# First version of a raw-Bass cross-attention kernel: head pairs, streamed context, split-float32r scores, unshifted softmax, output projection, residual and layer norm

A Trainium2 kernel in raw Bass, reviewed for correctness before it was run.

## The reference

~~~python
import numpy as np
import jax
import jax.numpy as jnp
def _softmax(x, axis=-1):
    return jax.nn.softmax(x, axis=axis)
def _gelu(x):
    return jax.nn.gelu(x, approximate=True)
def _silu(x):
    return jax.nn.silu(x)
def _sigmoid(x):
    return jax.nn.sigmoid(x)
def _layernorm(x, axis=-1, eps=1e-05):
    m = jnp.mean(x, axis=axis, keepdims=True)
    v = jnp.var(x, axis=axis, keepdims=True)
    return (x - m) / jnp.sqrt(v + eps)
def _scatter_add(tgt, idx, src, axis=0):
    return tgt.at[idx].add(src)
def _segment_sum(src, seg, n):
    return jax.ops.segment_sum(src, seg, n)
kernel_name = 'mk_xattn_seq_d1_seqx_r8_5d478d'
def setup_inputs(seed: int=0):
    np.random.seed(seed)
    _w = jnp.asarray
    def _rec_inputs():
        import jax
        import jax.numpy as jnp
        _rk = jax.random.key(seed)
        x = -0.0002928 + 1 * jax.random.normal(jax.random.fold_in(_rk, 1), (1, 1024, 128), jnp.float32)
        _lenS = 1024 - jax.random.randint(jax.random.fold_in(_rk, 7), (1,), 0, max(1, 1024 // 4) + 1, jnp.int32)
        _lenS2 = 6404 - jax.random.randint(jax.random.fold_in(_rk, 8), (1,), 0, max(1, 6404 // 4) + 1, jnp.int32)
        _ctx_1024P = jax.random.normal(jax.random.fold_in(_rk, 11), (1, 16, 128), jnp.float32)
        _ctx_1024c = jax.random.dirichlet(jax.random.fold_in(_rk, 511), 0.3 * jnp.ones((16,), jnp.float32), (1, 6404))
        _ctx_1024t = jnp.einsum('bsk,bkd->bsd', _ctx_1024c, _ctx_1024P)
        _ctx_1024t = _ctx_1024t * jax.lax.rsqrt(jnp.mean(jnp.square(_ctx_1024t)) + 1e-12) * 0.953939
        ctx_1024 = -1.39393e-06 + 0.999914 * (_ctx_1024t + 0.3 * jax.random.normal(jax.random.fold_in(_rk, 611), (1, 6404, 128), jnp.float32))
        return (x, ctx_1024)
    x, ctx_1024 = _rec_inputs()
    def _L0_xattn_setup():
        import jax, jax.numpy as jnp
        import numpy as np
        N_HEADS, D_MODEL, D_K, D_V = (16, 128, 64, 64)
        B, S = (2, 256)
        key = jax.random.key(seed)
        k = jax.random.split(key, 7)
        s = 1.0 / np.sqrt(D_MODEL)
        return {'input_Q': jax.random.normal(k[0], (B, S, D_MODEL), jnp.float32), 'input_K': jax.random.normal(k[1], (B, S, D_MODEL), jnp.float32), 'input_V': jax.random.normal(k[2], (B, S, D_MODEL), jnp.float32), 'W_Q': jax.random.normal(k[3], (D_MODEL, N_HEADS * D_K), jnp.float32) * s, 'W_K': jax.random.normal(k[4], (D_MODEL, N_HEADS * D_K), jnp.float32) * s, 'W_V': jax.random.normal(k[5], (D_MODEL, N_HEADS * D_V), jnp.float32) * s, 'W_O': jax.random.normal(k[6], (N_HEADS * D_V, D_MODEL), jnp.float32) * s}
    _L0_xattn_all = _L0_xattn_setup()
    _L0_xattn_in = {k: v for k, v in _L0_xattn_all.items() if k in ('W_Q', 'W_K', 'W_V', 'W_O')}
    del _L0_xattn_all
    return {'x': x, 'ctx_1024': ctx_1024, 'L0_xattn_W_Q': _L0_xattn_in['W_Q'], 'L0_xattn_W_K': _L0_xattn_in['W_K'], 'L0_xattn_W_V': _L0_xattn_in['W_V'], 'L0_xattn_W_O': _L0_xattn_in['W_O']}
def reference(x, ctx_1024, L0_xattn_W_Q, L0_xattn_W_K, L0_xattn_W_V, L0_xattn_W_O):
    import jax
    import jax.numpy as jnp
    def _L0_xattn_ref(input_Q, input_K, input_V, W_Q, W_K, W_V, W_O):
        import jax, jax.numpy as jnp
        import numpy as np
        N_HEADS, D_MODEL, D_K, D_V = (16, 128, 64, 64)
        B, S = (2, 256)
        b = input_Q.shape[0]
        Q = (input_Q @ W_Q).reshape(b, -1, N_HEADS, D_K).transpose(0, 2, 1, 3)
        K = (input_K @ W_K).reshape(b, -1, N_HEADS, D_K).transpose(0, 2, 1, 3)
        V = (input_V @ W_V).reshape(b, -1, N_HEADS, D_V).transpose(0, 2, 1, 3)
        scores = jnp.einsum('bhqd,bhkd->bhqk', Q, K) / np.sqrt(D_K)
        attn = jax.nn.softmax(scores, axis=-1)
        context = jnp.einsum('bhqk,bhkd->bhqd', attn, V)
        context = context.transpose(0, 2, 1, 3).reshape(b, -1, N_HEADS * D_V)
        out = context @ W_O + input_Q
        mu = jnp.mean(out, axis=-1, keepdims=True)
        var = jnp.var(out, axis=-1, keepdims=True)
        return (out - mu) / jnp.sqrt(var + 1e-05)
    x = _L0_xattn_ref(x, ctx_1024, ctx_1024, L0_xattn_W_Q, L0_xattn_W_K, L0_xattn_W_V, L0_xattn_W_O)
    return x
_drawn_inputs = setup_inputs
def setup_inputs(seed=0):
    import zlib
    import numpy as np
    out = dict(_drawn_inputs(seed))
    spreads = {}
    factors = {}
    for name, (base, spread) in spreads.items():
        noise = np.random.default_rng([zlib.crc32(name.encode()), seed]).standard_normal(out[name].shape)
        drawn = base * np.exp(spread * noise) if base else spread * noise
        out[name] = jnp.asarray(drawn.astype(out[name].dtype))
    for name, factor in factors.items():
        out[name] = (out[name] * factor).astype(out[name].dtype)
    return out
~~~

## The kernel

A first version; none has passed the check yet.

The kernel computes 16-head cross-attention of 1024 queries over 6404 context rows, two heads at a time, then the output projection, residual and layer norm. Context blocks stream through a three-slot ring plus a tail slot, and K and V are projected on the fly. Scores use high and low float32r parts of Q and K, so that two fast matmuls give close to full float32 accuracy. Each engine runs its own loop nest under hand-written semaphores, and the next pair's projections overlap the end of the current pair.

~~~python
import concourse.bass as bass
from concourse import mybir
from contextlib import ExitStack
F32 = mybir.dt.float32
F32R = mybir.dt.float32r
I32 = mybir.dt.int32
ALU = mybir.AluOpType
ACT = mybir.ActivationFunctionType
AX = mybir.AxisListType
def cross_attention_kernel(nc: bass.Bass, xT: bass.AP, x: bass.AP, ctxT: bass.AP, w_q: bass.AP,
                           w_k: bass.AP, w_v: bass.AP, w_o: bass.AP, out: bass.AP):
    D, NQ = xT.shape
    NK = ctxT.shape[1]
    HD = w_q.shape[1]
    DH = 64
    PAIRS = HD // (2 * DH)
    SCALE = float(DH) ** -0.5
    P = 128
    QH = 512
    NQH = NQ // QH
    QT = NQ // P
    CHUNKS = -(-NK // P)
    LAST_KEYS = NK - (CHUNKS - 1) * P
    BLOCK = 4
    BK = BLOCK * P
    FULL_BLOCKS = NK // BK
    TAIL_KEYS = NK - FULL_BLOCKS * BK
    TAIL_COLS = (CHUNKS - FULL_BLOCKS * BLOCK) * P
    RING = 3
    TAIL_SLOT = RING
    RING_COLS = RING * BK + TAIL_COLS
    LOOP_STEPS = RING * BLOCK
    LOOPS = FULL_BLOCKS // RING - 1
    FIRST_STRAIGHT = 1 + LOOPS * LOOP_STEPS
    assert CHUNKS % RING == 0 and FULL_BLOCKS % RING == 0 and PAIRS % 2 == 0
    EPS = 1e-5
    SUM_MOST, SUM_LEAST = 1e20, 1e-20
    Q_STEPS = [FIRST_STRAIGHT, FIRST_STRAIGHT + 1, FIRST_STRAIGHT + 2, FIRST_STRAIGHT + 4]
    K_NEXT_STEP = 4 * FULL_BLOCKS
    def slot_of(b):
        return TAIL_SLOT if b == FULL_BLOCKS else b % RING
    def straight_uses(last):
        uses = []
        for c in range(CHUNKS):
            if c % BLOCK == 0 and c // BLOCK < FULL_BLOCKS:
                uses.append((c, ("k", c // BLOCK + 1)))
            if not last and c in Q_STEPS:
                uses.append((c, ("q", Q_STEPS.index(c))))
            if not last and c == K_NEXT_STEP:
                uses.append((c, ("k", 0)))
        return uses
    PRO_USES = 5
    PAIR_USES = len(straight_uses(False))
    NEXT_STEP_USE = {last: {c: (n, w) for n, (c, w) in enumerate(straight_uses(last))} for last in (False, True)}
    ctx = ExitStack()
    with ctx:
        def sb(name, shape, dt=F32):
            return ctx.enter_context(nc.sbuf_tensor(name, shape, dt))
        def pb(name, shape):
            return ctx.enter_context(nc.psum_tensor(name, shape, F32))
        def sem(name):
            return ctx.enter_context(nc.semaphore(name))
        xT_sb = sb("xT_sb", [P, NQ])
        x_sb = sb("x_sb", [P, QT, D])
        wo_sb = sb("wo_sb", [P, PAIRS, D])
        wq_dup = sb("wq_dup", [P, 2, 2, 2, DH])
        wk_sb = sb("wk_sb", [P, 2, 2 * DH])
        wv_sb = sb("wv_sb", [P, 2, 2 * DH])
        ctx_ring = sb("ctx_ring", [P, RING_COLS])
        k_parts = sb("k_parts", [P, 2, RING_COLS], F32R)
        q_parts = sb("q_parts", [P, 2, 2, 2, NQ], F32R)
        probs = sb("probs", [P, RING * 2 * NQ])
        v_ring = sb("v_ring", [P, RING, 2 * DH])
        sums = sb("sums", [P, 2, 2, NQ])
        o_raw = sb("o_raw", [P, NQ])
        inv_sum = sb("inv_sum", [P, NQ])
        limits = sb("limits", [P, 2, PAIRS * NQH])
        attn = sb("attn", [P, PAIRS, NQ])
        y = sb("y", [P, QT, D])
        stats = sb("stats", [P, QT, 6])
        mean_var = sb("mean_var", [P, QT, 2])
        inv_var = sb("inv_var", [P, QT])
        rstd = sb("rstd", [P, QT])
        ones = sb("ones", [P, DH])
        p_view = probs[:, :].rearrange("p (s h q) -> p s h q", s=RING, h=2)
        s_ps = pb("s_ps", [P, 2, NQ])
        o_ps = pb("o_ps", [P, NQ])
        kq_ps = pb("kq_ps", [P, QH])
        v_ps = pb("v_ps", [P, QH])
        den_ps = [kq_ps, v_ps]
        x_loaded = sem("x_loaded")
        xres_loaded = sem("xres_loaded")
        w_loaded = [sem(f"w_loaded{i}") for i in range(2)]
        ctx_loaded = [sem(f"ctx_loaded{i}") for i in range(RING + 1)]
        consts_ready = sem("consts_ready")
        kq_proj_done = sem("kq_proj_done")
        kq_high_ready = sem("kq_high_ready")
        kq_split = sem("kq_split")
        v_proj_done = sem("v_proj_done")
        v_ready = sem("v_ready")
        scores_ready = sem("scores_ready")
        probs_ready = sem("probs_ready")
        sums_done = sem("sums_done")
        pv_done = sem("pv_done")
        o_raw_ready = sem("o_raw_ready")
        den_done = sem("den_done")
        inv_ready = sem("inv_ready")
        limits_done = sem("limits_done")
        norm_done = sem("norm_done")
        y_done = sem("y_done")
        add_done = sem("add_done")
        ln_step = sem("ln_step")
        inv_var_ready = sem("inv_var_ready")
        rstd_ready = sem("rstd_ready")
        ln_done = sem("ln_done")
        stored = sem("stored")
        PV_CREDIT, SUM_CREDIT = RING, 2 * RING
        def use(pair, n):
            return PRO_USES + PAIR_USES * pair + n + 1
        def k_use(b, last):
            return [n for n, (_, w) in enumerate(straight_uses(last)) if w == ("k", b)][0]
        def run_pairs(eng, body):
            body(0, 0, True, False)
            with eng.Fori(0, PAIRS // 2 - 1) as i:
                for parity in (1, 0):
                    body(2 * i + (1 if parity else 2), parity, False, False)
            body(PAIRS - 1, 1, False, True)
        def run_steps(eng, step):
            step(0, 0, False)
            with eng.Fori(0, LOOPS) as j:
                for k in range(1, 1 + LOOP_STEPS):
                    step(LOOP_STEPS * j + k, k, True)
            for c in range(FIRST_STRAIGHT, CHUNKS):
                step(c, c, False)
        def cols_of(k, looped):
            b = k // BLOCK
            s = b % RING if looped else slot_of(b)
            return s * BK + (k % BLOCK) * P
        block = ctx.enter_context(nc.Block())
        @block.sync
        def _(sp):
            def load_w(pair, parity):
                cols = bass.ds(pair * 2 * DH, 2 * DH)
                src_q = w_q[:, cols].rearrange("p (h n) -> p h n", h=2)
                for copy in range(2):
                    sp.dma_start(wq_dup[:, parity, :, copy, :], src_q).then_inc(w_loaded[parity], 16)
                sp.dma_start(wk_sb[:, parity, :], w_k[:, cols]).then_inc(w_loaded[parity], 16)
                sp.dma_start(wv_sb[:, parity, :], w_v[:, cols]).then_inc(w_loaded[parity], 16)
            def load_ctx(b, s):
                n = TAIL_KEYS if s == TAIL_SLOT else BK
                sp.dma_start(ctx_ring[:, s * BK:s * BK + n],
                             ctxT[:, bass.ds(b * BK, n)]).then_inc(ctx_loaded[s], 16)
            load_w(0, 0)
            sp.dma_start(xT_sb[:, :], xT).then_inc(x_loaded, 16)
            for b in range(RING):
                load_ctx(b, b)
            load_w(1, 1)
            load_ctx(FULL_BLOCKS, TAIL_SLOT)
            sp.dma_start(x_sb[:, :, :], x.rearrange("(t p) d -> p t d", p=P)).then_inc(xres_loaded, 16)
            sp.dma_start(wo_sb[:, :, :], w_o.rearrange("(t p) d -> p t d", p=P)).then_inc(xres_loaded, 16)
            def rest_of_pair(pair, loop_eng):
                with loop_eng.Fori(1, FULL_BLOCKS // RING) as j:
                    for s in range(RING):
                        sp.wait_ge(v_proj_done, CHUNKS * pair + BLOCK * RING * j + (BLOCK * (s - RING) + BLOCK))
                        load_ctx(RING * j + s, s)
            rest_of_pair(0, sp)
            with sp.Fori(0, PAIRS // 2 - 1) as i:
                for parity in (1, 0):
                    pair = 2 * i + (1 if parity else 2)
                    for b in range(RING):
                        sp.wait_ge(v_proj_done, CHUNKS * pair - CHUNKS + BLOCK * (b + FULL_BLOCKS - RING + 1))
                        load_ctx(b, b)
                    sp.wait_ge(v_proj_done, CHUNKS * pair)
                    load_w(pair + 1, 1 - parity)
                    load_ctx(FULL_BLOCKS, TAIL_SLOT)
                    rest_of_pair(pair, sp)
            for b in range(RING):
                sp.wait_ge(v_proj_done, CHUNKS * (PAIRS - 2) + BLOCK * (b + FULL_BLOCKS - RING + 1))
                load_ctx(b, b)
            sp.wait_ge(v_proj_done, CHUNKS * (PAIRS - 1))
            load_ctx(FULL_BLOCKS, TAIL_SLOT)
            rest_of_pair(PAIRS - 1, sp)
            out_t = out.rearrange("(t p) d -> p t d", p=P)
            for h in range(2):
                sp.wait_ge(ln_done, (h + 1) * QT // 2)
                ts = slice(h * QT // 2, (h + 1) * QT // 2)
                sp.dma_start(out_t[:, ts, :], y[:, ts, :]).then_inc(stored, 16)
            sp.wait_ge(stored, 32)
        @block.gpsimd
        def _(pool):
            nc.gpsimd.memset(ctx_ring[:, RING * BK + TAIL_KEYS:RING_COLS], 0.0).then_inc(consts_ready, 1)
            nc.gpsimd.memset(ones[:, :], 1.0).then_inc(consts_ready, 1)
            def pair_end(pair, parity, first, last):
                for h in range(NQH):
                    q = slice(h * QH, (h + 1) * QH)
                    pool.wait_ge(inv_ready, NQH * pair + h + 1)
                    pool.wait_ge(o_raw_ready, NQH * pair + h + 1)
                    nc.gpsimd.tensor_tensor(out=attn[:, bass.ds(pair, 1), q].rearrange("p a q -> p (a q)"),
                                            in0=o_raw[:, q], in1=inv_sum[:, q], op=ALU.mult).then_inc(norm_done, 1)
            run_pairs(pool, pair_end)
        @block.tensor
        def _(pe):
            pe.sem_inc(pv_done, PV_CREDIT)
            def project_k(b_slot, parity, uses_before, first_use=False):
                n = TAIL_COLS if b_slot == TAIL_SLOT else BK
                pe.wait_ge(kq_split, uses_before)
                nc.tensor.matmul(kq_ps[:, 0:n], wk_sb[:, parity, :], ctx_ring[:, b_slot * BK:b_slot * BK + n],
                                 start=True, stop=True).then_inc(kq_proj_done, 1)
            def project_q(n, parity, uses_before):
                head, h = n // NQH, n % NQH
                if uses_before is not None:
                    pe.wait_ge(kq_split, uses_before)
                nc.tensor.matmul(kq_ps[:, :], wq_dup[:, parity, head, :, :].rearrange("p c n -> p (c n)"),
                                 xT_sb[:, h * QH:(h + 1) * QH], start=True, stop=True).then_inc(kq_proj_done, 1)
            def project_v(cols, parity, before):
                if before is not None:
                    pe.wait_ge(v_ready, before)
                nc.tensor.matmul(v_ps[:, 0:2 * DH], ctx_ring[:, cols:cols + P], wv_sb[:, parity, :],
                                 start=True, stop=True).then_inc(v_proj_done, 1)
            def scores(cols, parity, exps_before):
                for head in range(2):
                    if exps_before is not None:
                        pe.wait_ge(probs_ready, exps_before + head + 1)
                    for h in range(NQH):
                        q = slice(h * QH, (h + 1) * QH)
                        for part in range(2):
                            last = nc.tensor.matmul(s_ps[:, head, q], k_parts[:, head, cols:cols + P],
                                                    q_parts[:, parity, head, part, q],
                                                    start=(part == 0), stop=(part == 1))
                    last.then_inc(scores_ready, 1)
            def pv(p_slot, start, stop):
                for h in range(NQH):
                    q = slice(h * QH, (h + 1) * QH)
                    for head in range(2):
                        rows = slice(head * DH, (head + 1) * DH)
                        last = nc.tensor.matmul(o_ps[rows, q], v_ring[:, p_slot, rows], p_view[:, p_slot, head, q],
                                                start=start, stop=stop)
                last.then_inc(pv_done, 1)
            pe.wait_ge(w_loaded[0], 64)
            pe.wait_ge(x_loaded, 16)
            for n in range(4):
                project_q(n, 0, n if n else None)
            pe.wait_ge(ctx_loaded[0], 16)
            project_k(0, 0, 4)
            project_v(0, 0, None)
            pe.wait_ge(kq_split, PRO_USES)
            scores(0, 0, None)
            def pair_body(pair, parity, first, last):
                step_uses = NEXT_STEP_USE[last]
                g0 = CHUNKS * pair
                if not first:
                    pe.wait_ge(inv_ready, NQH * pair)
                def step(c, k, looped):
                    following = k + 1
                    at_end = not looped and following == CHUNKS
                    g = g0 + c
                    if at_end:
                        if not last:
                            pe.wait_ge(kq_split, use(pair, PAIR_USES - 1))
                            scores(0, 1 - parity, 2 * g)
                    else:
                        if following % BLOCK == 0:
                            if looped:
                                pe.wait_ge(kq_split, use(pair, 0) + (c - k) // BLOCK + (k + 1) // BLOCK - 1)
                            else:
                                pe.wait_ge(kq_split, use(pair, k_use(following // BLOCK, last)))
                        scores(cols_of(following, looped), parity, 2 * g)
                    if looped and k % BLOCK == 0:
                        s = (k // BLOCK + 1) % RING
                        loops_before = (c - k) // LOOP_STEPS
                        pe.wait_ge(ctx_loaded[s], (loops_before + (k // BLOCK + 1) // RING + 1
                                                   + pair * (FULL_BLOCKS // RING)) * 16)
                        project_k(s, parity, use(pair, 0) + (c - k) // BLOCK + k // BLOCK - 1)
                    if not looped and c in step_uses:
                        n, (what, b) = step_uses[c]
                        if what == "q":
                            if b == 0:
                                pe.wait_ge(w_loaded[1 - parity], w_need(pair, parity, first))
                            project_q(b, 1 - parity, use(pair, n) - 1)
                        elif b == 0:
                            pe.wait_ge(ctx_loaded[0], (pair + 1) * (16 * (FULL_BLOCKS // RING)) + 16)
                            project_k(0, 1 - parity, use(pair, n) - 1)
                        else:
                            s = slot_of(b)
                            if s == TAIL_SLOT:
                                if first:
                                    pe.wait_ge(consts_ready, 2)
                                pe.wait_ge(ctx_loaded[s], pair * 16 + 16)
                            else:
                                pe.wait_ge(ctx_loaded[s], pair * (16 * (FULL_BLOCKS // RING)) + 16 * (b // RING + 1))
                            project_k(s, parity, use(pair, n) - 1)
                    if at_end:
                        if not last:
                            project_v(0, 1 - parity, g + 1)
                    else:
                        project_v(cols_of(following, looped), parity, g + 1)
                    if not looped and k == 0 and not first:
                        pe.wait_ge(o_raw_ready, NQH * pair)
                    pe.wait_ge(v_ready, g + 1)
                    if at_end and last:
                        pe.wait_ge(probs_ready, 2 * g + 2)
                    pv(k % RING, not looped and k == 0, at_end)
                run_steps(pe, step)
                pe.wait_ge(sums_done, 2 * (g0 + CHUNKS) + SUM_CREDIT)
                if first:
                    pe.wait_ge(consts_ready, 2)
                for h in range(NQH):
                    if h == 0:
                        pe.wait_ge(kq_split, use(pair, len(straight_uses(last)) - 1))
                    else:
                        pe.wait_ge(v_ready, g0 + CHUNKS + (0 if last else 1))
                    for head in range(2):
                        rows = slice(head * DH, (head + 1) * DH)
                        last_mm = nc.tensor.matmul(den_ps[h][rows, :], ones[:, :],
                                                   sums[:, parity, head, h * QH:(h + 1) * QH], start=True, stop=True)
                    last_mm.then_inc(den_done, 1)
            def w_need(pair, parity, first):
                return 64 if first else 32 * pair + (32 + 64 if parity else 64)
            run_pairs(pe, pair_body)
            y_ps = s_ps[:, :, :].rearrange("p h q -> p (h q)")
            pe.wait_ge(norm_done, NQH * PAIRS)
            pe.wait_ge(xres_loaded, 32)
            for t in range(QT):
                for pair in range(PAIRS):
                    last = nc.tensor.matmul(y_ps[:, (t % 4) * QH + (t // 4) * D:(t % 4) * QH + (t // 4 + 1) * D],
                                            attn[:, pair, t * P:(t + 1) * P],
                                            wo_sb[:, pair, :], start=(pair == 0), stop=(pair == PAIRS - 1))
                if t >= 4 or True:
                    last.then_inc(y_done, 1)
        @block.scalar
        def _(act):
            def high_k(slot):
                n = TAIL_COLS if slot == TAIL_SLOT else BK
                cols = slice(slot * BK, slot * BK + n)
                nc.scalar.activation(k_parts[0:DH, 0, cols], kq_ps[0:DH, 0:n], ACT.Copy)
                nc.scalar.activation(k_parts[DH:P, 1, cols], kq_ps[DH:P, 0:n], ACT.Copy).then_inc(kq_high_ready, 1)
            def high_q(n, parity):
                head, h = n // NQH, n % NQH
                nc.scalar.activation(q_parts[:, parity, head, 0, h * QH:(h + 1) * QH], kq_ps[:, :],
                                     ACT.Copy).then_inc(kq_high_ready, 1)
            def exps(g, p_slot):
                act.wait_ge(pv_done, g + (PV_CREDIT - RING + 1))
                act.wait_ge(sums_done, 2 * g + (SUM_CREDIT - 2 * RING + 2))
                for head in range(2):
                    act.wait_ge(scores_ready, 2 * g + head + 1)
                    nc.scalar.activation(p_view[:, p_slot, head, :], s_ps[:, head, :], ACT.Exp,
                                         scale=SCALE).then_inc(probs_ready, 1)
            for n in range(4):
                act.wait_ge(kq_proj_done, n + 1)
                high_q(n, 0)
            act.wait_ge(kq_proj_done, PRO_USES)
            high_k(0)
            exps(0, 0)
            def pair_body(pair, parity, first, last):
                g0 = CHUNKS * pair
                step_uses = NEXT_STEP_USE[last]
                def step(c, k, looped):
                    at_end = not looped and k + 1 == CHUNKS
                    if not (at_end and last):
                        exps(g0 + c + 1, (k + 1) % RING)
                    if looped and k % BLOCK == 0:
                        act.wait_ge(kq_proj_done, use(pair, 0) + (c - k) // BLOCK + k // BLOCK)
                        high_k((k // BLOCK + 1) % RING)
                    if not looped and c in step_uses:
                        n, (what, b) = step_uses[c]
                        act.wait_ge(kq_proj_done, use(pair, n))
                        if what == "q":
                            high_q(b, 1 - parity)
                        else:
                            high_k(slot_of(b))
                run_steps(act, step)
                act.wait_ge(pv_done, g0 + CHUNKS + PV_CREDIT)
                for h in range(NQH):
                    if not first:
                        act.wait_ge(norm_done, NQH * (pair - 1) + h + 1)
                    nc.scalar.activation(o_raw[:, h * QH:(h + 1) * QH], o_ps[:, h * QH:(h + 1) * QH],
                                         ACT.Copy).then_inc(o_raw_ready, 1)
            run_pairs(act, pair_body)
            act.wait_ge(inv_var_ready, 1)
            nc.scalar.activation(rstd[:, :], inv_var[:, :], ACT.Sqrt).then_inc(rstd_ready, 1)
        @block.vector
        def _(dve):
            dve.sem_inc(sums_done, SUM_CREDIT)
            def low_k(slot):
                n = TAIL_COLS if slot == TAIL_SLOT else BK
                cols = slice(slot * BK, slot * BK + n)
                nc.vector.tensor_tensor(out=k_parts[DH:P, 0, cols], in0=kq_ps[0:DH, 0:n],
                                        in1=k_parts[0:DH, 0, cols].bitcast(F32), op=ALU.subtract)
                nc.vector.tensor_tensor(out=k_parts[0:DH, 1, cols], in0=kq_ps[DH:P, 0:n],
                                        in1=k_parts[DH:P, 1, cols].bitcast(F32), op=ALU.subtract).then_inc(kq_split, 1)
            def low_q(n, parity):
                head, h = n // NQH, n % NQH
                q = slice(h * QH, (h + 1) * QH)
                nc.vector.tensor_tensor(out=q_parts[:, parity, head, 1, q], in0=kq_ps[:, :],
                                        in1=q_parts[:, parity, head, 0, q].bitcast(F32),
                                        op=ALU.subtract).then_inc(kq_split, 1)
            def take_v(g, slot):
                dve.wait_ge(v_proj_done, g + 1)
                dve.wait_ge(pv_done, g + (PV_CREDIT - RING + 1))
                nc.vector.tensor_copy(v_ring[:, slot, :], v_ps[:, 0:2 * DH]).then_inc(v_ready, 1)
            def add_sums(g, p_slot, parity, new, rows):
                for head in range(2):
                    dve.wait_ge(probs_ready, 2 * g + head + 1)
                    if new:
                        nc.vector.tensor_copy(sums[:, parity, head, :], p_view[:, p_slot, head, :]).then_inc(sums_done, 1)
                    else:
                        dve.wait_ge(sums_done, 2 * g + head + (SUM_CREDIT - 1))
                        nc.vector.tensor_tensor(out=sums[0:rows, parity, head, :], in0=sums[0:rows, parity, head, :],
                                                in1=p_view[0:rows, p_slot, head, :], op=ALU.add).then_inc(sums_done, 1)
            for n in range(4):
                dve.wait_ge(kq_high_ready, n + 1)
                low_q(n, 0)
            dve.wait_ge(kq_high_ready, PRO_USES)
            low_k(0)
            take_v(0, 0)
            add_sums(0, 0, 0, True, P)
            def pair_body(pair, parity, first, last):
                g0 = CHUNKS * pair
                step_uses = NEXT_STEP_USE[last]
                def step(c, k, looped):
                    at_end = not looped and k + 1 == CHUNKS
                    g = g0 + c + 1
                    if not (at_end and last):
                        take_v(g, (k + 1) % RING)
                        if at_end:
                            add_sums(g, 0, 1 - parity, True, P)
                        else:
                            add_sums(g, (k + 1) % RING, parity, False,
                                     LAST_KEYS if not looped and k + 2 == CHUNKS else P)
                    if looped and k % BLOCK == 0:
                        dve.wait_ge(kq_high_ready, use(pair, 0) + (c - k) // BLOCK + k // BLOCK)
                        low_k((k // BLOCK + 1) % RING)
                    if not looped and c in step_uses:
                        n, (what, b) = step_uses[c]
                        dve.wait_ge(kq_high_ready, use(pair, n))
                        if what == "q":
                            low_q(b, 1 - parity)
                        else:
                            low_k(slot_of(b))
                run_steps(dve, step)
                for h in range(NQH):
                    dve.wait_ge(den_done, NQH * pair + h + 1)
                    if not first:
                        dve.wait_ge(norm_done, NQH * (pair - 1) + h + 1)
                    nc.vector.reciprocal(inv_sum[:, h * QH:(h + 1) * QH], den_ps[h][:, :]).then_inc(inv_ready, 1)
                for h in range(NQH):
                    dve.wait_ge(inv_ready, NQH * pair + h + 1)
                    for n, extreme in enumerate((ALU.max, ALU.min)):
                        nc.vector.tensor_reduce(out=limits[:, n, bass.ds(NQH * pair + h, 1)],
                                                in_=inv_sum[:, h * QH:(h + 1) * QH],
                                                axis=AX.X, op=extreme).then_inc(limits_done, 1)
            run_pairs(dve, pair_body)
            y_ps = s_ps[:, :, :].rearrange("p h q -> p (h q)")
            dve.wait_ge(xres_loaded, 32)
            for t in range(QT):
                dve.wait_ge(y_done, min(t + 5, QT))
                nc.vector.tensor_tensor(out=y[:, t, :], in0=y_ps[:, (t % 4) * QH + (t // 4) * D:(t % 4) * QH + (t // 4 + 1) * D],
                                        in1=x_sb[:, t, :], op=ALU.add).then_inc(ln_step, 1)
            for t in range(QT):
                dve.wait_ge(ln_step, t + 1)
                nc.vector.bn_stats(stats[:, t, :], y[:, t, :]).then_inc(ln_step, 1)
            for t in range(QT):
                dve.wait_ge(ln_step, QT + t + 1)
                nc.vector.bn_aggr(mean_var[:, t, :], stats[:, t, :]).then_inc(ln_step, 1)
            dve.wait_ge(ln_step, 3 * QT)
            nc.vector.tensor_scalar(out=inv_var[:, :], in0=mean_var[:, :, 1], scalar1=EPS, scalar2=None,
                                    op0=ALU.add).then_inc(ln_step, 1)
            dve.wait_ge(ln_step, 3 * QT + 1)
            nc.vector.reciprocal(inv_var[:, :], inv_var[:, :]).then_inc(inv_var_ready, 1)
            dve.wait_ge(rstd_ready, 1)
            for t in range(QT):
                nc.vector.tensor_scalar(out=y[:, t, :], in0=y[:, t, :], scalar1=mean_var[:, t, 0:1],
                                        scalar2=rstd[:, t:t + 1], op0=ALU.subtract,
                                        op1=ALU.mult).then_inc(ln_done, 1)
def kernel(**inputs):
    import numpy as np
    import concourse.bacc as bacc
    from concourse import mybir as mb
    from concourse.bass_utils import run_bass_kernel_spmd
    x = np.asarray(inputs["x"])[0]
    context = np.asarray(inputs["ctx_1024"])[0]
    arrays = {
        "in_xT": np.ascontiguousarray(x.T),
        "in_x": np.ascontiguousarray(x),
        "in_ctxT": np.ascontiguousarray(context.T),
        "in_wq": np.ascontiguousarray(inputs["L0_xattn_W_Q"]),
        "in_wk": np.ascontiguousarray(inputs["L0_xattn_W_K"]),
        "in_wv": np.ascontiguousarray(inputs["L0_xattn_W_V"]),
        "in_wo": np.ascontiguousarray(inputs["L0_xattn_W_O"]),
    }
    nc = bacc.Bacc("TRN2", target_bir_lowering=False, num_devices=1)
    args = [nc.dram_tensor(n, a.shape, mb.dt.from_np(a.dtype), kind="ExternalInput").ap() for n, a in arrays.items()]
    out = nc.dram_tensor("out_0", x.shape, mb.dt.from_np(x.dtype), kind="ExternalOutput").ap()
    cross_attention_kernel(nc, *args, out)
    r = run_bass_kernel_spmd(nc, [arrays], core_ids=[0])
    return r.results[0]["out_0"].reshape(1, *x.shape)
~~~

## The check

The check is the build for the chip, then a run in the instruction-level simulator with its race detector on. The run must end, and the outputs must be finite and agree with the reference within bounds. The ways it can end:

A. it passes
B. a data race: two accesses to the same memory (SBUF, PSUM or DRAM) that nothing orders, a PSUM bank conflict among them
C. a semaphore race: a wait that different increments can meet, or an increment or clear that is not ordered with a wait and can change what the wait sees
D. deadlock or hang: instructions wait on each other for ever, whether the build finds the cycle, the simulator stops, or the run times out
E. NaN or inf turns up in an output or on the way
F. wrong values: finite, but they differ from the reference by more than the check allows
G. a read of memory that was never written or still holds another tile's data, or an access out of bounds
H. the build refuses the kernel: no space, an operand or instruction that the hardware rules do not allow, or a check of the builder such as low-precision accumulation
I. the chip stops the program with an error

## The review, before the run

**Sizes.** `CHUNKS`=51, `FULL_BLOCKS`=12, `TAIL_KEYS`=260, `LAST_KEYS`=4, `LOOPS`=3, `FIRST_STRAIGHT`=37, `PAIR_USES`=17 (12 in the last pair). SBUF takes about 157 KiB per partition. PSUM takes 4+2+1+1 = 8 banks, exactly full.

**kq_ps.** The chain is project, `kq_proj_done`, ACT high part, `kq_high_ready`, DVE low part, `kq_split`, next project. ACT and DVE never read the bank together. Block b is use b-1 for blocks 1 to 10. In the loop b = 3j + k//4 + 1, and `use(pair, 0) + (c - k) // BLOCK + k // BLOCK` gives that index. Straight uses 10–16 are q0, q1, q2, k11, q3, k12, k0; no step holds two.

**kq_ps and v_ps as denominators.** `den_ps` waits for the pair's last `kq_split`, and for `v_ready` at g0+52 (g0+51 in the last pair). The next pair opens with `pe.wait_ge(inv_ready, NQH * pair)`, so the reciprocals have read both banks before they are rewritten.

**s_ps.** Scores of chunk g+1 wait for `probs_ready` 2g+head+1. The heads use different banks.

**o_ps.** The first PV of a pair waits for `o_raw_ready`. Both heads start groups in one bank but in different quadrants. The Trainium skill's page "PSUM — Partial Sum Buffer" limits the clearing to the written quadrants, so neither erases the other.

**probs and v_ring.** With credit 3, `pv_done >= G+1` means chunk G-3 has been consumed. With credit 6, `sums_done >= 2G+2` means its two sums are finished. 51 is divisible by 3, so slots stay aligned across pairs. Each credit is observed before the first real increment of its semaphore can happen.

**sums.** An accumulation waits for 2g+head-1 real increments, which is exactly the previous write of that head. The other parity is overwritten only after `den_done` of the preceding pair.

**ctx_ring and weights.** Block 3j+s waits for 12j+4(s-3)+4 V projections, the end of the block three earlier. The next pair's blocks wait for 40, 44 and 48. Weights and tail wait for all 51. `ctx_loaded` rises by 64 per pair and ring slot, 16 for the tail. `w_need` gives 64, 128, 128, 192, 192 and so on, matching four DMAs per load. No two batches on one semaphore overlap.

**k_parts and q_parts.** Block b is projected after the scores of chunk 4b-3, past every chunk of block b-3. q parity alternates and is rewritten a whole pair later.

**Pair boundary.** The denominators need sums through chunk 50 and the next chunk's V copy. Those need only PV through chunk 48 and work already issued. `o_raw` and `inv_sum` wait on the previous pair's `norm_done`. No cycle was found.

**Padding.** Tail columns 1796–1919 are zeroed, and PE waits `consts_ready`. Padded keys have V = 0, and only 4 rows of the last chunk enter the sums.

**Tail of the kernel.** `y_ps` puts tiles t and t+4 in one bank. `min(t + 5, QT)` makes DVE wait for the second tile, so PE never writes the bank being read. The later `start` clears bits, not data. The `ln_step` waits cover same-engine reads at 8, 16, 24 and 25. `limits` is never consumed, which is harmless.

**Numerics.** Scores have standard deviation near 1, so an unshifted exp is safe. PV and both remaining projections use float32. The split recovers float32r rounding.

**Operands.** `low_k` has one PSUM and one SBUF input on the same start partition; only its output shifts by 64. This avoids the two-SBUF-input quadrant hang on the Trainium skill's page "VectorE: DVE Perf Modes".

**Least trust.** The builder must accept `(c - k) // LOOP_STEPS` on a loop expression, many register-valued waits, and the merge in `attn[:, bass.ds(pair, 1), q].rearrange("p a q -> p (a q)")`, whose first dimension has size 1 and a non-matching stride. Second is `high_k` and `low_k`, where one increment on the second instruction covers both; in-order completion makes that sound.

A 0.64, B 0.08, C 0.04, D 0.05, E 0.01, F 0.05, G 0.02, H 0.10, I 0.01

Forecast: A

## The result

The version passed the check.

## Why

The pass shows that the build accepted the kernel, the run ended, the race detector found nothing and the outputs met the bounds. The reasons below come from reading the code. No run with a part left out is shown, so every slip named here is not run.

**Probabilities into PV.** PE has no separate wait on `probs_ready` before most PV matmuls. The order comes from the scores of the following chunk: `pe.wait_ge(probs_ready, exps_before + head + 1)` with `exps_before` = 2g waits for both exps of chunk g, and `pv` of chunk g follows in PE's program order. The last chunk, g = 407, has no following scores, so the code adds `if at_end and last:` with `pe.wait_ge(probs_ready, 2 * g + 2)`. Without it that PV would read `probs` while ACT could still be writing.

**Ring reuse.** ACT waits for `pv_done` at g+1 with 3 credits in it, so g-2 real increments have arrived and chunk g-3, the slot's last user, is consumed. The `sums_done` wait at 2g+2 with 6 credits gives 2g-4 real sums, again through chunk g-3. With one more credit and the same threshold, the `pv_done` wait would prove chunk g-4 and no more. The `scores_ready` wait would still cover the slot, since PE issues PV of chunk g-2 before the scores of chunk g and its matmuls complete in order.

**One bank for K, Q and a denominator.** Each use of `kq_ps` waits for the previous `kq_split`. The numbering survives the mixed loop because uses 0 to 9 are blocks 1 to 10. The straight part then follows `straight_uses` as q0, q1, q2, k11, q3, k12, k0. At q1, for example, an index one too low would let PE write the bank while ACT or DVE reads it. The denominators wait for the last split and for `v_ready`. The next pair waits for `inv_ready` before it projects again.

**Two groups in one bank.** In `o_ps` and `den_ps` the heads occupy rows 0–63 and 64–127, so `start` of one clears no bits of the other. In `y_ps` tiles t and t+4 share a bank, and `min(t + 5, QT)` holds DVE until tile t+4 is finished. Waiting for t+1 would leave a PE write and a DVE read of the same bank unordered.

**Context and weights.** Block 3j+s is reloaded after 12j+4(s-3)+4 V projections of the pair, which is the end of the slot's previous block. The K projection of that block is earlier on PE, so it is covered too. Each load on a ring semaphore is consumed before the next starts. `w_need` is 64, 128, 128, 192, 192, 256, 256 for pairs 0 to 6, in step with four DMAs per batch.

**The score split.** `k_parts` holds the high part of a head in one half of the rows and the low part in the other. `wq_dup` repeats Q in both halves. The two matmuls, over high Q and low Q, therefore sum all four products. Without the duplicate columns the low K rows would meet the wrong Q.

**Padding.** The memset zeroes columns 1796 to 1919. Padded keys give exp(0) = 1 but V = 0, and `LAST_KEYS` = 4 keeps them out of the denominator.

The evidence does not settle how much numerical margin remains. It does not show that every wait is needed. `limits` is written and never read, and `SUM_MOST, SUM_LEAST` are unused, so no range check on the unshifted softmax is active. Other input scales are not run.

## On a chip

A simulator pass does not show that the chip rounds an ACT copy into float32r as the simulator does; nothing shown settles this, and the score split depends on it. The Trainium skill's page "VectorE: DVE Perf Modes" also warns that high-rate semaphore increments can deadlock another engine, and by the code PE, ACT and DVE all increment in every chunk; no chip run is shown.

## The review in hindsight

The forecast was right. What decided it was putting real numbers on the counters: the two credits, the use indices across loop and straight steps, the 40, 44 and 48 thresholds for the next pair's context blocks, and the `w_need` series. The pair boundary was also traced as a dependency chain, and no cycle was found.

There is one real gap. The review covers when a `probs` slot may be overwritten, but never says what orders ACT's write before PE's PV read. That order is indirect, through the scores of the next chunk, and needs the special case `if at_end and last:`. It holds, but a reader of the review could not tell that it had been checked.

The line "The split recovers float32r rounding" is likewise stated without pairing the rows of `k_parts` and `wq_dup`, which is where a wrong result could have come from.

The doubt about the builder, over loop-expression division and the `attn` rearrange, was fairly placed; the pass answers it.

## What to carry to other kernels

In a hand-synchronised pipeline, list for every buffer both the write-before-read order and the read-before-overwrite order. Where one is implied by a wait placed for another buffer, check the first and last trip, where that wait may be missing. When a semaphore starts with credits, subtract them and name the exact chunk each threshold proves finished. When accumulation groups that each begin with `start` share a PSUM bank, check that they lie in different 32-partition quadrants or that one is finished before the next starts, and, within a quadrant, hold readers until the bank's last writer is done and later writers until its readers are done.
